# A change to a kernel

A Trainium2 kernel in Tile for eight cores. Each change is traced through the code before it is run; then its result is given, and at the end why.

## The inputs

From the reference program:

~~~python
kernel_name = 'mk_adj_resnorm_d2_adj_512_ea45e1'
~~~

The reference program's inputs, by name, type and shape, before any split over the cores:

~~~text
x: bfloat16 [3327, 512]
adj: bfloat16 [3327, 3327]
L0_gnn_W: bfloat16 [4, 512, 128]
L0_gnn_b: bfloat16 [4, 128]
L0_gnn_a_self: bfloat16 [4, 128]
L0_gnn_a_neigh: bfloat16 [4, 128]
L1_gnn_W_sa: bfloat16 [512, 512]
L1_gnn_a_sa: bfloat16 [1, 1024]
L1_gnn_W_gcnb: bfloat16 [512, 512]
L1_gnn_b_gcnb: bfloat16 [512]
L1_gnn_Wa: bfloat16 [1, 1024]
L1_gnn_ba: bfloat16 [1]
L1_gnn_Wb: bfloat16 [1, 1024]
L1_gnn_bb: bfloat16 [1]
~~~

## The kernel

This version passes the check below.

~~~python
from concourse import mybir
import concourse.bass as bass
from concourse.expressions import smin
from concourse.masks import make_identity
BF = mybir.dt.bfloat16
F32 = mybir.dt.float32
ALU = mybir.AluOpType
AF = mybir.ActivationFunctionType
ET = mybir.EngineType
GROUPS = [list(range(8))]
D = 512
H = 4
NR = 416
NJ = [128, 128, 128, 32]
OFF = [0, 128, 288, 256]
POOL_SLOTS = {0, 2, 4, 6, 9, 12, 14, 17, 19, 22}
def ti(s):
    return 3 * (s % 8) + s // 8 if s < 24 else s
def input_shard_spec():
    return {}
def kernel(tc, ins, outs):
    nc = tc.nc
    with tc.manual_schedule(engines={ET.PE, ET.Activation, ET.DVE, ET.Pool, ET.SP}):
        body(tc, nc, ins, outs[0])
def body(tc, nc, ins, out):
    x, adj = ins["x"], ins["adj"]
    pid = nc.partition_id()
    q0 = pid * 128
    ra = pid * 16 + 3072
    rb = smin(pid * 16 + 3200, 3311)
    ctx = []
    def open_pool(**k):
        p = tc.tile_pool(**k)
        ctx.append(p)
        return p.__enter__()
    cst = open_pool(name="cst", bufs=1)
    pp = open_pool(name="psum", bufs=8, space=bass.MemoryType.PSUM)
    work = open_pool(name="work", bufs=2)
    ppool = open_pool(name="ppool", bufs=10)
    def bank(dt=F32):
        return pp.tile([128, 512 if dt == F32 else 1024], dt, name="bank", tag="bank")
    warm = cst.tile([128, D], BF, name="warm")
    nc.vector.memset(warm[:], 0.0)
    A3 = cst.tile([128, 3328], BF, name="A3")
    nc.vector.memset(A3[:], 0.0)
    W0 = cst.tile([128, H, 4, 128], BF, name="W0")
    nc.scalar.dma_start(out=W0[:], in_=ins["L0_gnn_W"][:, :, :].rearrange("h (p c) o -> p h c o", c=4))
    sm = cst.tile([8, 128], BF, name="sm")
    brow = cst.tile([1, 2, D], BF, name="brow")
    Xo = cst.tile([128, 4, D], BF, name="Xo")
    nc.gpsimd.memset(Xo[:, 3, :], 0.0)
    xm = x[0:3072, :].rearrange("(j q) f -> q j f", j=3)
    am = adj[0:3072, :].rearrange("(j q) f -> q j f", j=3)
    nc.sync.dma_start(out=sm[0:4, :], in_=ins["L0_gnn_a_self"][:, :])
    nc.scalar.dma_start(out=sm[4:8, :], in_=ins["L0_gnn_a_neigh"][:, :])
    nc.sync.dma_start(out=Xo[:, 0:3, :], in_=xm[bass.ds(q0, 128), :, :])
    nc.sync.dma_start(out=Xo[0:16, 3, :], in_=x[bass.ds(ra, 16), :])
    nc.sync.dma_start(out=Xo[16:32, 3, :], in_=x[bass.ds(rb, 16), :])
    Ac = [cst.tile([128, 3, 1024 if cc < 3 else 256], BF, name=f"Ac{cc}", tag=f"big{cc}") for cc in range(4)]
    def load_a(eng, cc):
        lo, w = 1024 * cc, (1024 if cc < 3 else 255)
        eng.dma_start(out=Ac[cc][:, :, 0:w], in_=am[bass.ds(q0, 128), :, lo:lo + w])
    load_a(nc.sync, 0)
    nc.sync.dma_start(out=A3[0:16, 0:3327], in_=adj[bass.ds(ra, 16), :])
    nc.sync.dma_start(out=A3[16:32, 0:3327], in_=adj[bass.ds(rb, 16), :])
    nc.scalar.dma_start(out=brow[:, 0, :], in_=ins["L0_gnn_b"][:, :].rearrange("(a h) o -> a (h o)", a=1))
    ident = cst.tile([128, 128], BF, name="ident")
    make_identity(nc, ident[:])
    ones = cst.tile([128, 128], BF, name="ones")
    nc.vector.memset(ones[:], 1.0)
    bw = bank()
    def filler(k, n=512):
        for _ in range(k):
            nc.tensor.matmul(bw[:, 0:n], lhsT=warm[:, 0:128], rhs=warm[:, 0:n], start=True, stop=True)
    filler(12)
    mhalf = cst.tile([128, 1], F32, name="mhalf")
    nc.vector.memset(mhalf[:], -0.5)
    town = cst.tile([128, 4, H], F32, name="town")
    nc.vector.memset(town[:], 0.0)
    sown = cst.tile([128, 4, H], F32, name="sown")
    nc.vector.memset(sown[:], 0.0)
    A25 = cst.tile([128, 4, 128], BF, name="A25")
    nc.gpsimd.memset(A25[:], 0.0)
    def arow(s, j):
        if s == 25:
            return A25[:, j, :]
        if j == 3:
            return A3[:, 128 * s:128 * s + 128]
        return Ac[s // 8][:, j, 128 * (s % 8):128 * (s % 8) + 128]
    aT = cst.tile([128, 8], BF, name="aT")
    b = bank(BF)
    nc.tensor.transpose(b[:, 0:8], sm[:], ident[:8, :8])
    nc.vector.tensor_copy(aT[:], b[:, 0:8])
    def wT_mm(src):
        bs = []
        for h2 in range(2):
            b = bank(BF)
            for hi in range(2):
                for c in range(4):
                    nc.tensor.transpose(b[:, 512 * hi + 128 * c:512 * hi + 128 * c + 128], src(c, 2 * h2 + hi), ident[:])
            bs.append(b)
        return bs
    def wT_ev(bs, dst, engs):
        for h2, b in enumerate(bs):
            dv = dst[:, 2 * h2:2 * h2 + 2, :].rearrange("p a b -> p (a b)")
            if engs[h2] == 0:
                nc.vector.tensor_copy(dv, b[:])
            else:
                nc.scalar.copy(dv, b[:])
    W0T = cst.tile([128, 4, D], BF, name="W0T", tag="WT")
    wT_ev(wT_mm(lambda c, h: W0[:, h, c, :]), W0T, (0, 1))
    XT = cst.tile([128, 4, NR], BF, name="XT", tag="XT")
    for c2 in range(2):
        b = bank(BF)
        bv = b[:].rearrange("p (c n) -> p c n", c=2)
        for ci in range(2):
            for j in range(4):
                nc.tensor.transpose(bv[:, ci, OFF[j]:OFF[j] + NJ[j]], Xo[:, j, (2 * c2 + ci):D:4], ident[:, :NJ[j]])
        if c2 == 0:
            nc.vector.tensor_copy(XT[:, 0:2, :], bv[:, :, 0:NR])
        else:
            nc.scalar.copy(XT[:, 2:4, :], bv[:, :, 0:NR])
    filler(2, 384)
    b = bank()
    Wa = cst.tile([128, 4, 8], BF, name="Wa")
    bv = b[:, 0:32].rearrange("p (c k) -> p c k", c=4)
    for h in range(H):
        for c in range(4):
            nc.tensor.matmul(bv[:, c, h:8:4], lhsT=W0T[:, h, 128 * c:128 * c + 128], rhs=aT[:, h:8:4], start=True, stop=True)
    nc.vector.tensor_copy(Wa[:], bv)
    tall = cst.tile([128, 26, H], F32, name="tall")
    FA = [cst.tile([128, 8 if j < 3 else 2, 516], BF, name=f"FA{j}", tag=f"fa{j}") for j in range(4)]
    AT = cst.tile([128, 26, NR], BF, name="AT")
    abank = {}
    def build_mm(s0):
        b = bank(BF)
        bv = b[:].rearrange("p (c n) -> p c n", c=2)
        for si in range(2):
            for j in range(4):
                nc.tensor.transpose(bv[:, si, OFF[j]:OFF[j] + NJ[j]], arow(s0 + si, j), ident[:, :NJ[j]])
        abank[s0] = bv
    def build_ev(s0, eng):
        if eng == 0:
            nc.vector.tensor_copy(AT[:, s0:s0 + 2, :], abank[s0][:, :, 0:NR])
        else:
            nc.scalar.copy(AT[:, s0:s0 + 2, :], abank[s0][:, :, 0:NR])
    filler(2, 384)
    with tc.collective(replica_groups=GROUPS, shared_outs=[tall[:]] + [f[:] for f in FA], sems=5) as cc:
        sem = cc.sems
        b = bank()
        for j in range(4):
            for c in range(4):
                nc.tensor.matmul(b[:NJ[j], 8 * j:8 * j + 8], lhsT=XT[:, c, OFF[j]:OFF[j] + NJ[j]], rhs=Wa[:, c, :],
                                 start=c == 0, stop=c == 3)
        nc.vector.tensor_copy(town[:, 0:3, :], b[:, 0:24].rearrange("p (j h) -> p j h", h=8)[:, :, 4:8])
        nc.vector.tensor_copy(town[0:32, 3, :], b[0:32, 28:32])
        nc.vector.memset(Ac[1][0:1, 0, 0:2], 0.0)
        inc = cc.remote_dma_broadcast_einops(
            tall[:, 0:24, :].rearrange("p (r j) h -> p r (j h)", j=3), town[:, 0:3, :].rearrange("p j h -> p (j h)"),
            remote_sem=sem[0], repeat="R p f -> S p R f")
        inc += cc.remote_dma_broadcast_einops(tall[:, 24, :], town[0:16, 3, :], remote_sem=sem[0], repeat="R p f -> S (R p) f")
        inc += cc.remote_dma_broadcast_einops(tall[:, 25, :], town[16:32, 3, :], remote_sem=sem[0], repeat="R p f -> S (R p) f")
        nc.vector.tensor_copy(sown[:, 0:3, :], b[:, 0:24].rearrange("p (j h) -> p j h", h=8)[:, :, 0:4])
        nc.vector.tensor_copy(sown[0:32, 3, :], b[0:32, 24:28])
        wown = cst.tile([128, 4, H], F32, name="wown")
        nc.scalar.activation(wown[:], town[:], AF.Exp)
        u = cst.tile([128, H, NR], BF, name="u", tag="u")
        sB = cst.tile([128, NR], F32, name="sB", tag="sB")
        def own_s(h):
            b = bank()
            for c in range(4):
                nc.tensor.matmul(b[:, 0:NR], lhsT=Wa[:, c, h:h + 1].to_broadcast([128, 128]), rhs=XT[:, c, :], start=c == 0, stop=c == 3)
            if h < 3:
                nc.scalar.activation(u[:, h, :], b[:, 0:NR], AF.Exp, scale=0.8)
            else:
                nc.vector.tensor_copy(sB[:], b[:, 0:NR])
        finc = {}
        fbank = {}
        def feats_mm(j):
            n = NJ[j]
            b = bank()
            for c in range(4):
                nc.tensor.matmul(b[:n, :], lhsT=XT[:, c, OFF[j]:OFF[j] + n], rhs=W0[:, :, c, :], start=c == 0, stop=False)
            nc.tensor.matmul(b[:n, :], lhsT=ones[0:1, 0:n], rhs=brow[:, 0, :], start=False, stop=True)
            fbank[j] = b
        def feats(j):
            n = NJ[j]
            b = fbank[j]
            f = cst.tile([128, H, 129], BF, name=f"fo{j}", tag=f"fo{j}")
            nc.vector.tensor_tensor(f[:n, :, 0:128], b[:n, :].rearrange("p (h o) -> p h o", h=H),
                                    wown[:n, j, :].unsqueeze(2).to_broadcast([n, H, 128]), ALU.mult)
            nc.vector.tensor_copy(f[:n, :, 128:129], wown[:n, j, :].unsqueeze(2))
            fs = f[:].rearrange("p h o -> p (h o)")
            if j < 3:
                finc[j] = cc.remote_dma_broadcast_einops(FA[j][:], fs, remote_sem=sem[1 + j], repeat="R p f -> S p R f")
            else:
                i0 = cc.remote_dma_broadcast_einops(FA[3][:, 0, :], fs[0:16], remote_sem=sem[4], repeat="R p f -> S (R p) f")
                i0 += cc.remote_dma_broadcast_einops(FA[3][:, 1, :], fs[16:32], remote_sem=sem[4], repeat="R p f -> S (R p) f")
                finc[3] = i0
        own_s(3)
        own_s(0)
        build_mm(0)
        build_ev(0, 0)
        own_s(1)
        own_s(2)
        load_a(nc.sync, 1)
        build_mm(2)
        feats_mm(0)
        build_mm(4)
        feats_mm(1)
        build_mm(6)
        feats_mm(2)
        feats_mm(3)
        cc.wait_inc(sem[0], inc, acquire=[tall[:]])
        nt8 = cst.tile([128, 26, H], F32, name="nt8")
        nc.vector.tensor_scalar(nt8[:], tall[:], -0.8, None, ALU.mult)
        v = cst.tile([128, 26, H], F32, name="v")
        nc.scalar.activation(v[:], nt8[:], AF.Exp)
        acc = [bank() for _ in range(4)]
        accR = bank()
        def aslice(jn, h):
            q = 4 * jn + h
            return acc[q // 3], 129 * (q % 3)
        pend = []
        done = [0, 0]
        def flush():
            for (P, f) in pend:
                for h in range(H):
                    nc.tensor.matmul(accR[32 * h:32 * h + 32, 0:129], lhsT=P[:, h, OFF[3]:OFF[3] + 32], rhs=f[:, 129 * h:129 * h + 129],
                                     start=done[1] == 0, stop=done[1] == 25, tile_position=(0, 32 * h), skip_group_check=True)
                done[1] += 1
            pend.clear()
        def mm(s, P):
            f = FA[s // 8][:, s % 8, :]
            for jn in range(3):
                for h in range(H):
                    a, o = aslice(jn, h)
                    nc.tensor.matmul(a[:, o:o + 129], lhsT=P[:, h, OFF[jn]:OFF[jn] + 128], rhs=f[:, 129 * h:129 * h + 129],
                                     start=(done[0] == 0 and o == 0), stop=done[0] == 25, skip_group_check=True)
            done[0] += 1
            pend.append((P, f))
            if done[0] in (5, 10, 15, 20, 23, 26):
                flush()
        Ps, Pts, rrs = {}, {}, {}
        due = []
        WsT = cst.tile([128, 4, D], BF, name="WsT", tag="WT")
        Wsa = cst.tile([128, 4, D], BF, name="Wsa")
        aT1 = cst.tile([128, 24], BF, name="aT1")
        V = cst.tile([128, 4, 2], BF, name="V")
        def act_r(i):
            rrs[i] = work.tile([128, NR], F32, name="rr", bufs=3)
            nc.scalar.activation(rrs[i][:], sB[:], AF.Relu, bias=tall[:, ti(i), 3:4])
        def mask(i):
            P = ppool.tile([128, H, NR], BF, name="P", tag="P")
            eng = nc.gpsimd if i in POOL_SLOTS else nc.vector
            eng.tensor_tensor(P[:], Pts.pop(i)[:], AT[:, i, :].unsqueeze(1).to_broadcast([128, H, NR]), ALU.mult)
            Ps[i] = P
            due.append((i + (4 if i in POOL_SLOTS and i < 20 else 3 if i in POOL_SLOTS else 1), i))
            due.sort()
        def step(i):
            if i % 2 == 0 and i + 8 < 26:
                build_mm(i + 8)
            Pts[i] = work.tile([128, H, NR], BF, name="Pt", tag="Pt", bufs=4)
            if i + 1 < 26:
                act_r(i + 1)
            nc.scalar.activation(Pts[i][:, 3, :], rrs.pop(i)[:], AF.Exp, scale=0.8, bias=nt8[:, ti(i), 3:4])
            if i % 2 == 1 and i >= 3 and i + 5 < 26:
                build_ev(i + 5, 1)
            for h in range(3):
                nc.vector.tensor_scalar(Pts[i][:, h, :], u[:, h, :], v[:, ti(i), h:h + 1], None, ALU.max)
            if i > 0:
                mask(i - 1)
            if i in (1, 2, 3):
                feats(i)
            for _ in range(2):
                if i >= 5 and due and due[0][0] <= i - 1:
                    s_ = due.pop(0)[1]
                    mm(s_, Ps.pop(s_))
            if i == 20:
                wsb.append(wT_mm(lambda c, o: Wsa[:, c, 128 * o:128 * o + 128]))
            if i == 24:
                b = bank(BF)
                nc.tensor.transpose(b[:, 0:24], sm1[:], ident[:24, :24])
                nc.scalar.copy(aT1[:], b[:, 0:24])
        wsb = []
        act_r(0)
        step(0)
        feats(0)
        nc.vector.memset(Ac[2][0:1, 0, 0:2], 0.0)
        load_a(nc.sync, 2)
        load_a(nc.sync, 3)
        build_ev(2, 1)
        step(1)
        build_ev(4, 1)
        step(2)
        build_ev(6, 1)
        step(3)
        for j in range(4):
            cc.wait_inc(sem[1 + j], finc[j], acquire=[FA[j][:]])
    nc.vector.memset(Wsa[0:1, 0, 0:2], 0.0)
    nc.sync.dma_start(out=Wsa[:], in_=ins["L1_gnn_W_sa"][:, :].rearrange("(c p) f -> p c f", p=128))
    Wg = cst.tile([128, 4, D], BF, name="Wg")
    nc.sync.dma_start(out=Wg[:], in_=ins["L1_gnn_W_gcnb"][:, :].rearrange("(c p) f -> p c f", p=128))
    sm1 = cst.tile([24, 128], BF, name="sm1")
    nc.sync.dma_start(out=sm1[0:8, :], in_=ins["L1_gnn_a_sa"][:, :].rearrange("a (c p) -> (a c) p", p=128))
    nc.sync.dma_start(out=sm1[8:16, :], in_=ins["L1_gnn_Wa"][:, :].rearrange("a (c p) -> (a c) p", p=128))
    nc.sync.dma_start(out=sm1[16:24, :], in_=ins["L1_gnn_Wb"][:, :].rearrange("a (c p) -> (a c) p", p=128))
    nc.sync.dma_start(out=brow[:, 1, :], in_=ins["L1_gnn_b_gcnb"][:].rearrange("(a f) -> a f", a=1))
    bab = cst.tile([1, 2], BF, name="bab")
    nc.sync.dma_start(out=bab[:, 0:1], in_=ins["L1_gnn_ba"][:].rearrange("(a f) -> a f", a=1))
    nc.sync.dma_start(out=bab[:, 1:2], in_=ins["L1_gnn_bb"][:].rearrange("(a f) -> a f", a=1))
    for i in range(4, 26):
        step(i)
        if i == 11:
            nc.gpsimd.tensor_copy(A25[:, 0:3, 0:112], Ac[3][:, :, 128:240])
            nc.gpsimd.tensor_copy(A25[:, 0:3, 113:128], Ac[3][:, :, 240:255])
            nc.gpsimd.tensor_copy(A25[0:32, 3, 0:112], A3[0:32, 3200:3312])
            nc.gpsimd.tensor_copy(A25[0:32, 3, 113:128], A3[0:32, 3312:3327])
    mask(25)
    wT_ev(wsb[0], WsT, (1, 1))
    for _, s in due:
        mm(s, Ps.pop(s))
    b = bank()
    bv = b[:, 0:8].rearrange("p (c k) -> p c k", c=4)
    for c in range(4):
        for oc in range(4):
            nc.tensor.matmul(bv[:, c, :], lhsT=WsT[:, oc, 128 * c:128 * c + 128], rhs=aT1[:, oc:8:4], start=oc == 0, stop=oc == 3)
    vbank = bv
    def ln_a(y, p, eps):
        st = work.tile([128, 6], F32, name="st")
        nc.vector.bn_stats(st[p, :], y)
        return st, y, p, eps
    def ln_b(q):
        st, y, p, eps = q
        mv = work.tile([128, 2], F32, name="mv", bufs=3)
        nc.vector.bn_aggr(mv[p, :], st[p, :])
        rstd = work.tile([128, 1], F32, name="rstd", bufs=3)
        ve = work.tile([128, 1], F32, name="ve")
        nc.vector.tensor_scalar(ve[p, :], mv[p, 1:2], eps, None, ALU.add)
        nc.gpsimd.tensor_tensor(rstd[p, :], ve[p, :], mhalf[p, :], ALU.pow)
        return y, p, mv, rstd
    def ln_c(q, dst):
        y, p, mv, rstd = q
        nc.vector.tensor_scalar(dst, y, mv[p, 0:1], rstd[p, :], ALU.subtract, ALU.mult)
    at = cst.tile([128, 4, D], BF, name="at")
    def norm(j):
        rz = work.tile([128, H], F32, name="rz", bufs=4)
        if j < 3:
            h = 0
            while h < H:
                a, o = aslice(j, h)
                k = min(H - h, 3 - o // 129)
                nc.vector.reciprocal(rz[:, h:h + k], a[:, o + 128:o + 129 * k:129])
                h += k
            for h in range(H):
                a, o = aslice(j, h)
                if j == 0 and h >= 2:
                    nc.vector.tensor_scalar(at[:, j, 128 * h:128 * h + 128], a[:, o:o + 128], rz[:, h:h + 1], 0.0, ALU.mult, ALU.max)
                else:
                    nc.scalar.activation(at[:, j, 128 * h:128 * h + 128], a[:, o:o + 128], AF.Relu, scale=rz[:, h:h + 1])
        else:
            nc.vector.reciprocal(rz[:, 0:1], accR[:, 128:129])
            for h in range(H):
                nc.scalar.activation(at[0:32, 3, 128 * h:128 * h + 128], accR[32 * h:32 * h + 32, 0:128], AF.Relu,
                                     scale=rz[32 * h:32 * h + 32, 0:1])
    x1 = cst.tile([128, 4, D], BF, name="x1")
    nc.gpsimd.memset(x1[:, 3, :], 0.0)
    x1T = cst.tile([128, 4, NR], BF, name="x1T", tag="XT")
    XA = [cst.tile([128, 8 if j < 3 else 2, D], BF, name=f"XA{j}", tag=f"big{j}") for j in range(4)]
    sro = cst.tile([128, 4], F32, name="sro")
    nc.gpsimd.memset(sro[:], 0.0)
    sra = cst.tile([128, 26], F32, name="sra")
    with tc.collective(replica_groups=GROUPS, shared_outs=[sra[:]] + [t[:] for t in XA], sems=6) as cc:
        sem = cc.sems
        xinc = {}
        def send_x(j, k=0):
            if j == 0:
                cs = slice(256 * k, 256 * k + 256)
                xinc[0, k] = cc.remote_dma_broadcast_einops(XA[0][:, :, cs], x1[:, 0, cs], remote_sem=sem[1 + 4 * k], repeat="R p f -> S p R f")
            elif j < 3:
                xinc[j] = cc.remote_dma_broadcast_einops(XA[j][:], x1[:, j, :], remote_sem=sem[1 + j], repeat="R p f -> S p R f")
            else:
                i0 = cc.remote_dma_broadcast_einops(XA[3][:, 0, :], x1[0:16, 3, :], remote_sem=sem[4], repeat="R p f -> S (R p) f")
                i0 += cc.remote_dma_broadcast_einops(XA[3][:, 1, :], x1[16:32, 3, :], remote_sem=sem[4], repeat="R p f -> S (R p) f")
                xinc[3] = i0
        bsr = bank()
        ys = {}
        def y_add(j):
            n = NJ[j]
            ys[j] = work.tile([128, D], BF, name="y", bufs=3)
            nc.vector.tensor_tensor(ys[j][:n, :], at[:n, j, :], Xo[:n, j, :], ALU.add)
        def bn(j):
            ys[j] = ln_b(ln_a(ys[j][:NJ[j], :], slice(0, NJ[j]), 1e-5))
        def x_fin(j):
            n = NJ[j]
            ln_c(ys.pop(j), x1[:n, j, :])
            if j == 0:
                send_x(0, 0)
                send_x(0, 1)
            elif j == 1:
                send_x(1)
        def x_t(j):
            n = NJ[j]
            b = bank(BF)
            bv = b[:, 0:512].rearrange("p (c n) -> p c n", c=4)
            for c in range(4):
                nc.tensor.transpose(bv[:, c, 0:n], x1[:, j, 128 * c:128 * c + 128], ident[:, :n])
            nc.scalar.copy(x1T[:, :, OFF[j]:OFF[j] + n], bv[:, :, 0:n])
            for c in range(4):
                nc.tensor.matmul(bsr[:n, j:j + 1], lhsT=x1T[:, c, OFF[j]:OFF[j] + n], rhs=V[:, c, 1:2], start=c == 0, stop=c == 3)
        norm(0)
        norm(1)
        nc.scalar.copy(V[:], vbank)
        y_add(0)
        bn(0)
        norm(2)
        y_add(1)
        x_fin(0)
        bn(1)
        norm(3)
        x_t(0)
        y_add(2)
        x_fin(1)
        bn(2)
        x_t(1)
        y_add(3)
        x_fin(2)
        bn(3)
        x_t(2)
        x_fin(3)
        x_t(3)
        nc.vector.tensor_copy(sro[:, 0:3], bsr[:, 0:3])
        nc.vector.tensor_copy(sro[0:32, 3:4], bsr[0:32, 3:4])
        inc = cc.remote_dma_broadcast_einops(sra[:, 0:24].rearrange("p (r j) -> p r j", j=3), sro[:, 0:3], remote_sem=sem[0], repeat="R p f -> S p R f")
        inc += cc.remote_dma_broadcast_einops(sra[:, 24:25], sro[0:16, 3:4], remote_sem=sem[0], repeat="R p f -> S (R p) f")
        inc += cc.remote_dma_broadcast_einops(sra[:, 25:26], sro[16:32, 3:4], remote_sem=sem[0], repeat="R p f -> S (R p) f")
        send_x(2)
        send_x(3)
        cc.wait_inc(sem[0], inc, acquire=[sra[:]])
        for k in range(2):
            cc.wait_inc(sem[1 + 4 * k], xinc[0, k], acquire=[XA[0][:, :, 256 * k:256 * k + 256]])
        for j in range(1, 4):
            cc.wait_inc(sem[1 + j], xinc[j], acquire=[XA[j][:]])
    slB = cst.tile([128, NR], F32, name="slB", tag="sB")
    b = bank()
    for c in range(4):
        nc.tensor.matmul(b[:, 0:NR], lhsT=V[:, c, 0:1].to_broadcast([128, 128]), rhs=x1T[:, c, :], start=c == 0, stop=c == 3)
    nc.scalar.copy(slB[:], b[:, 0:NR])
    x1d = cst.tile([128, 4, D], BF, name="x1d")
    nc.vector.tensor_scalar(x1d[:, 0:3, :], x1[:, 0:3, :], 2.0, None, ALU.mult)
    nc.vector.tensor_scalar(x1d[0:32, 3, :], x1[0:32, 3, :], 2.0, None, ALU.mult)
    esum = cst.tile([128, NR], F32, name="esum")
    nc.gpsimd.memset(esum[:], 0.0)
    nsr = cst.tile([128, 2, 26], F32, name="nsr")
    nc.vector.tensor_scalar(nsr[:, 0, :], sra[:], -1.0, None, ALU.mult)
    nc.vector.tensor_scalar(nsr[:, 1, :], sra[:], -0.01, None, ALU.mult)
    CH = ((0, 288, (0, 1, 3)), (288, NR, (2,)))
    es = []
    def egroup(g):
        s0, ns = 4 * g, min(4, 26 - 4 * g)
        Eq = ppool.tile([128, H, NR], BF, name="Eq", tag="P")
        E1 = work.tile([128, H, NR], BF, name="E1", tag="Pt", bufs=4)
        E2 = work.tile([128, H, NR], BF, name="E2", tag="Pt", bufs=4)
        for k in range(ns):
            s = s0 + k
            nc.scalar.activation(E1[:, k, :], slB[:], AF.Exp, scale=-1.0, bias=nsr[:, 0, ti(s):ti(s) + 1])
            nc.scalar.activation(E2[:, k, :], slB[:], AF.Exp, scale=-0.01, bias=nsr[:, 1, ti(s):ti(s) + 1])
        nc.vector.tensor_tensor(E1[:, 0:ns, :], E1[:, 0:ns, :], E2[:, 0:ns, :], ALU.min)
        nc.vector.tensor_tensor(Eq[:, 0:ns, :], E1[:, 0:ns, :], AT[:, s0:s0 + ns, :], ALU.mult)
        for k in range(ns):
            nc.gpsimd.tensor_tensor(esum[:], esum[:], Eq[:, k, :], ALU.add)
            es.append(Eq[:, k, :])
    def xcol(s, c):
        return XA[s // 8][:, s % 8, 128 * c:128 * c + 128]
    tsT = cst.tile([128, 4, NR], BF, name="tsT", tag="u")
    uT = cst.tile([128, 4, NR], BF, name="uT")
    ab = cst.tile([128, 4, 2], F32, name="ab")
    gb = cst.tile([128, 4, D], BF, name="gb")
    rden = cst.tile([128, 4], F32, name="rden")
    ox = [None] * 4
    def gates(j):
        n = NJ[j]
        ns = slice(OFF[j], OFF[j] + n)
        b = bank()
        for c in range(4):
            nc.tensor.matmul(b[:n, 0:2], lhsT=tsT[:, c, ns], rhs=aT1[:, 8 + c:24:8], start=c == 0, stop=False)
        for c in range(4):
            nc.tensor.matmul(b[:n, 0:2], lhsT=x1T[:, c, ns], rhs=aT1[:, 12 + c:24:8], start=False, stop=False)
        nc.tensor.matmul(b[:n, 0:2], lhsT=ones[0:1, 0:n], rhs=bab[:], start=False, stop=True)
        nc.scalar.activation(ab[:n, j, :], b[:n, 0:2], AF.Tanh, scale=0.5)
        nc.vector.tensor_scalar(ab[:n, j, :], ab[:n, j, :], 0.5, 0.5, ALU.mult, ALU.add)
        g = bank()
        for c in range(4):
            nc.tensor.matmul(g[:n, :], lhsT=tsT[:, c, ns], rhs=Wg[:, c, :], start=c == 0, stop=False)
        nc.tensor.matmul(g[:n, :], lhsT=ones[0:1, 0:n], rhs=brow[:, 1, :], start=False, stop=True)
        nc.scalar.activation(gb[:n, j, :], g[:n, :], AF.Copy, scale=ab[:n, j, 1:2])
    def den(j):
        n = NJ[j]
        b = bank()
        nc.tensor.matmul(b[:n, 0:1], lhsT=esb[:, OFF[j]:OFF[j] + n], rhs=ones[:, 0:1], start=True, stop=True)
        nc.vector.tensor_scalar(rden[:n, j:j + 1], b[:n, 0:1], 1e-5, None, ALU.add)
        nc.vector.reciprocal(rden[:n, j:j + 1], rden[:n, j:j + 1])
        nc.vector.tensor_tensor(rden[:n, j:j + 1], rden[:n, j:j + 1], ab[:n, j, 0:1], ALU.mult)
    PIECES = {0: (0, 0, 128), 1: (1, 0, 128), 3: (3, 0, 32), 4: (2, 0, 64), 5: (2, 64, 64)}
    hhs, zs, lns = {}, {}, {}
    def hh_mm(k):
        j, p0, n = PIECES[k]
        hhs[k] = bank()
        for c in range(4):
            nc.tensor.matmul(hhs[k][p0:p0 + n, :], lhsT=uT[:, c, OFF[j] + p0:OFF[j] + p0 + n], rhs=Wsa[:, c, :], start=c == 0, stop=c == 3,
                             tile_position=(0, p0) if n == 64 else None)
    def o_z(k):
        j, p0, n = PIECES[k]
        p = slice(p0, p0 + n)
        z = work.tile([128, D], F32, name="z")
        nc.vector.scalar_tensor_tensor(z[p, :], hhs[k][p, :], rden[p, j:j + 1], gb[p, j, :], ALU.mult, ALU.add)
        sg = work.tile([128, D], BF, name="sg")
        nc.scalar.activation(sg[p, :], z[p, :], AF.Tanh, scale=0.5)
        zs[k] = sg
    def o_y(k):
        j, p0, n = PIECES[k]
        p = slice(p0, p0 + n)
        y = work.tile([128, D], BF, name="y", bufs=3)
        nc.vector.tensor_tensor(y[p, :], zs[k][p, :], x1d[p, j, :], ALU.add)
        lns[k] = ln_b(ln_a(y[p, :], p, 4e-5))
    oxt = {}
    def o_c(k):
        j, p0, n = PIECES[k]
        if j not in oxt:
            oxt[j] = cst.tile([128, D], BF, name=f"ox{j}", tag=f"fo{j}")
        ln_c(lns[k], oxt[j][p0:p0 + n, :])
    def agg(lo, hi, rhs, slots, accs):
        for s in slots:
            for c in range(4):
                nc.tensor.matmul(accs[c][:, 0:hi - lo], lhsT=xcol(s, c), rhs=rhs(s)[:, lo:hi], start=s == 0, stop=s == 25)
    def evac(dst, lo, hi, accs, engs):
        for c in range(4):
            if engs[c] == 0:
                nc.vector.tensor_copy(dst[:, c, lo:hi], accs[c][:, 0:hi - lo])
            else:
                nc.scalar.copy(dst[:, c, lo:hi], accs[c][:, 0:hi - lo])
    at_rhs = lambda s: AT[:, s, :]
    e_rhs = lambda s: es[s]
    accT = [bank() for _ in range(4)]
    for half in range(2):
        for s in range(8):
            for c in (2 * half, 2 * half + 1):
                nc.tensor.matmul(accT[c][:, 0:NR], lhsT=xcol(s, c), rhs=AT[:, s, :], start=s == 0, stop=False)
    for s in range(8, 26):
        for c in range(4):
            nc.tensor.matmul(accT[c][:, 0:NR], lhsT=xcol(s, c), rhs=AT[:, s, :], start=False, stop=s == 25)
    for g in range(4):
        egroup(g)
    evac(tsT, 0, NR, accT, (0, 0, 0, 0))
    for g in range(4, 7):
        egroup(g)
    esb = cst.tile([128, NR], BF, name="esb")
    nc.gpsimd.tensor_copy(esb[:], esum[:])
    accE = [bank() for _ in range(4)]
    agg(0, 288, e_rhs, range(18), accE)
    gates(0)
    gates(1)
    agg(0, 288, e_rhs, range(18, 26), accE)
    evac(uT, 0, 288, accE, (0, 1, 0, 1))
    gates(3)
    gates(2)
    for j in (0, 1, 3, 2):
        den(j)
    OA = [cst.tile([128, 8 if j < 3 else 2, D], BF, name=f"OA{j}", tag=f"fa{j}") for j in range(4)]
    om = out[0:3072, :].rearrange("(j r p) f -> j p r f", r=8, j=3, p=128)
    with tc.collective(replica_groups=GROUPS, shared_outs=[t[:] for t in OA], sems=5) as cc:
        sem = cc.sems
        def send_o(k):
            j, p0, n = PIECES[k]
            o = oxt[j]
            if j < 3:
                i0 = cc.remote_dma_broadcast_einops(OA[j][p0:p0 + n], o[p0:p0 + n], remote_sem=sem[min(k, 2) if k < 3 else k - 1], repeat="R p f -> S p R f")
                cc.wait_inc(sem[min(k, 2) if k < 3 else k - 1], i0, acquire=[OA[j][p0:p0 + n]])
                nc.sync.dma_start(out=om[j][p0:p0 + n], in_=OA[j][p0:p0 + n])
            else:
                i0 = cc.remote_dma_broadcast_einops(OA[3][:, 0, :], o[0:16], remote_sem=sem[2], repeat="R p f -> S (R p) f")
                i0 += cc.remote_dma_broadcast_einops(OA[3][:, 1, :], o[16:32], remote_sem=sem[2], repeat="R p f -> S (R p) f")
                cc.wait_inc(sem[2], i0, acquire=[OA[3][:]])
                nc.sync.dma_start(out=out[3072:3200, :], in_=OA[3][:, 0, :])
                nc.sync.dma_start(out=out[3200:3312, :], in_=OA[3][0:112, 1, :])
                nc.sync.dma_start(out=out[3312:3327, :], in_=OA[3][113:128, 1, :])
        hh_mm(0)
        hh_mm(1)
        hh_mm(3)
        accE = [bank() for _ in range(4)]
        agg(288, 352, e_rhs, range(26), accE)
        o_z(0)
        o_z(1)
        o_y(0)
        o_z(3)
        o_y(1)
        o_c(0)
        send_o(0)
        o_y(3)
        o_c(1)
        send_o(1)
        o_c(3)
        send_o(3)
        evac(uT, 288, 352, accE, (0, 1, 0, 1))
        accE = [bank() for _ in range(4)]
        agg(352, NR, e_rhs, range(8), accE)
        hh_mm(4)
        agg(352, NR, e_rhs, range(8, 26), accE)
        o_z(4)
        o_y(4)
        o_c(4)
        send_o(4)
        evac(uT, 352, NR, accE, (0, 1, 0, 1))
        hh_mm(5)
        o_z(5)
        o_y(5)
        o_c(5)
        send_o(5)
    for p in reversed(ctx):
        p.__exit__(None, None, None)
~~~

## The check

Each version is built for the chip and then run in the instruction-level simulator with its race detector on. The run must end, and the outputs must be finite and agree with the reference within bounds. A version can fail by a data race, a semaphore race, a deadlock, NaN or inf, wrong values, a read of memory that it has not written, or a refusal by the build. The simulator fills memory that was never written with NaN and refuses most reads of bytes that still belong to an earlier tile. Tile gives a tile its slot at its first write; tiles of one tag take their slots in the order in which the code first writes them, while other ready work may be reordered; a deadlock over slots is found when the kernel is built.

## Change 1, to the kernel above

~~~diff
--- before.py
+++ after.py
@@ -354,7 +354,7 @@
                 h += k
             for h in range(H):
                 a, o = aslice(j, h)
-                if j == 0 and h >= 2:
+                if j == 0 and h == 3:
                     nc.vector.tensor_scalar(at[:, j, 128 * h:128 * h + 128], a[:, o:o + 128], rz[:, h:h + 1], 0.0, ALU.mult, ALU.max)
                 else:
                     nc.scalar.activation(at[:, j, 128 * h:128 * h + 128], a[:, o:o + 128], AF.Relu, scale=rz[:, h:h + 1])
@@ -419,15 +419,25 @@
         bn(1)
         norm(3)
         x_t(0)
+        filler(4)
         y_add(2)
         x_fin(1)
         bn(2)
         x_t(1)
+        filler(2)
         y_add(3)
         x_fin(2)
         bn(3)
         x_t(2)
         x_fin(3)
+        for k in range(2):
+            cc.wait_inc(sem[1 + 4 * k], xinc[0, k], acquire=[XA[0][:, :, 256 * k:256 * k + 256]])
+        accT = [bank() for _ in range(4)]
+        def a_half(half):
+            for s in range(8):
+                for c in (2 * half, 2 * half + 1):
+                    nc.tensor.matmul(accT[c][:, 0:NR], lhsT=XA[0][:, s, 128 * c:128 * c + 128], rhs=AT[:, s, :], start=s == 0, stop=False)
+        a_half(0)
         x_t(3)
         nc.vector.tensor_copy(sro[:, 0:3], bsr[:, 0:3])
         nc.vector.tensor_copy(sro[0:32, 3:4], bsr[0:32, 3:4])
@@ -436,40 +446,47 @@
         inc += cc.remote_dma_broadcast_einops(sra[:, 25:26], sro[16:32, 3:4], remote_sem=sem[0], repeat="R p f -> S (R p) f")
         send_x(2)
         send_x(3)
+        slB = cst.tile([128, NR], F32, name="slB", tag="sB")
+        esl = cst.tile([128, NR], BF, name="esl")
+        b = bank()
+        for c in range(4):
+            nc.tensor.matmul(b[:, 0:NR], lhsT=V[:, c, 0:1].to_broadcast([128, 128]), rhs=x1T[:, c, :], start=c == 0, stop=c == 3)
+        nc.scalar.activation(esl[:], b[:, 0:NR], AF.Exp, scale=-0.01)
+        nc.vector.tensor_copy(slB[:], b[:, 0:NR])
         cc.wait_inc(sem[0], inc, acquire=[sra[:]])
-        for k in range(2):
-            cc.wait_inc(sem[1 + 4 * k], xinc[0, k], acquire=[XA[0][:, :, 256 * k:256 * k + 256]])
         for j in range(1, 4):
             cc.wait_inc(sem[1 + j], xinc[j], acquire=[XA[j][:]])
-    slB = cst.tile([128, NR], F32, name="slB", tag="sB")
-    b = bank()
-    for c in range(4):
-        nc.tensor.matmul(b[:, 0:NR], lhsT=V[:, c, 0:1].to_broadcast([128, 128]), rhs=x1T[:, c, :], start=c == 0, stop=c == 3)
-    nc.scalar.copy(slB[:], b[:, 0:NR])
+    nsr = cst.tile([128, 26], F32, name="nsr")
+    nc.vector.tensor_scalar(nsr[:], sra[:], -1.0, None, ALU.mult)
+    esr = cst.tile([128, 26], F32, name="esr")
+    nc.scalar.activation(esr[:], sra[:], AF.Exp, scale=-0.01)
     x1d = cst.tile([128, 4, D], BF, name="x1d")
-    nc.vector.tensor_scalar(x1d[:, 0:3, :], x1[:, 0:3, :], 2.0, None, ALU.mult)
-    nc.vector.tensor_scalar(x1d[0:32, 3, :], x1[0:32, 3, :], 2.0, None, ALU.mult)
     esum = cst.tile([128, NR], F32, name="esum")
-    nc.gpsimd.memset(esum[:], 0.0)
-    nsr = cst.tile([128, 2, 26], F32, name="nsr")
-    nc.vector.tensor_scalar(nsr[:, 0, :], sra[:], -1.0, None, ALU.mult)
-    nc.vector.tensor_scalar(nsr[:, 1, :], sra[:], -0.01, None, ALU.mult)
     CH = ((0, 288, (0, 1, 3)), (288, NR, (2,)))
     es = []
-    def egroup(g):
+    e1s = {}
+    def e_act(g):
         s0, ns = 4 * g, min(4, 26 - 4 * g)
+        e1s[g] = work.tile([128, H, NR], BF, name="E1", tag="Pt", bufs=4)
+        for k in range(ns):
+            t_ = ti(s0 + k)
+            nc.scalar.activation(e1s[g][:, k, :], slB[:], AF.Exp, scale=-1.0, bias=nsr[:, t_:t_ + 1])
+    def e_dve(g):
+        s0, ns = 4 * g, min(4, 26 - 4 * g)
+        E1 = e1s.pop(g)
         Eq = ppool.tile([128, H, NR], BF, name="Eq", tag="P")
-        E1 = work.tile([128, H, NR], BF, name="E1", tag="Pt", bufs=4)
         E2 = work.tile([128, H, NR], BF, name="E2", tag="Pt", bufs=4)
         for k in range(ns):
-            s = s0 + k
-            nc.scalar.activation(E1[:, k, :], slB[:], AF.Exp, scale=-1.0, bias=nsr[:, 0, ti(s):ti(s) + 1])
-            nc.scalar.activation(E2[:, k, :], slB[:], AF.Exp, scale=-0.01, bias=nsr[:, 1, ti(s):ti(s) + 1])
+            t_ = ti(s0 + k)
+            nc.vector.tensor_scalar(E2[:, k, :], esl[:], esr[:, t_:t_ + 1], None, ALU.mult)
         nc.vector.tensor_tensor(E1[:, 0:ns, :], E1[:, 0:ns, :], E2[:, 0:ns, :], ALU.min)
         nc.vector.tensor_tensor(Eq[:, 0:ns, :], E1[:, 0:ns, :], AT[:, s0:s0 + ns, :], ALU.mult)
         for k in range(ns):
-            nc.gpsimd.tensor_tensor(esum[:], esum[:], Eq[:, k, :], ALU.add)
             es.append(Eq[:, k, :])
+            if s0 + k == 1:
+                nc.gpsimd.tensor_tensor(esum[:], es[0], es[1], ALU.add)
+            elif s0 + k > 1:
+                nc.gpsimd.tensor_tensor(esum[:], esum[:], Eq[:, k, :], ALU.add)
     def xcol(s, c):
         return XA[s // 8][:, s % 8, 128 * c:128 * c + 128]
     tsT = cst.tile([128, 4, NR], BF, name="tsT", tag="u")
@@ -541,31 +558,20 @@
                 nc.scalar.copy(dst[:, c, lo:hi], accs[c][:, 0:hi - lo])
     at_rhs = lambda s: AT[:, s, :]
     e_rhs = lambda s: es[s]
-    accT = [bank() for _ in range(4)]
-    for half in range(2):
-        for s in range(8):
-            for c in (2 * half, 2 * half + 1):
-                nc.tensor.matmul(accT[c][:, 0:NR], lhsT=xcol(s, c), rhs=AT[:, s, :], start=s == 0, stop=False)
+    a_half(1)
     for s in range(8, 26):
         for c in range(4):
             nc.tensor.matmul(accT[c][:, 0:NR], lhsT=xcol(s, c), rhs=AT[:, s, :], start=False, stop=s == 25)
-    for g in range(4):
-        egroup(g)
-    evac(tsT, 0, NR, accT, (0, 0, 0, 0))
-    for g in range(4, 7):
-        egroup(g)
+    e_act(0)
+    for g in range(7):
+        if g < 6:
+            e_act(g + 1)
+        e_dve(g)
+    nc.vector.tensor_scalar(x1d[:, 0:3, :], x1[:, 0:3, :], 2.0, None, ALU.mult)
+    nc.vector.tensor_scalar(x1d[0:32, 3, :], x1[0:32, 3, :], 2.0, None, ALU.mult)
+    evac(tsT, 0, NR, accT, (0, 1, 0, 1))
     esb = cst.tile([128, NR], BF, name="esb")
     nc.gpsimd.tensor_copy(esb[:], esum[:])
-    accE = [bank() for _ in range(4)]
-    agg(0, 288, e_rhs, range(18), accE)
-    gates(0)
-    gates(1)
-    agg(0, 288, e_rhs, range(18, 26), accE)
-    evac(uT, 0, 288, accE, (0, 1, 0, 1))
-    gates(3)
-    gates(2)
-    for j in (0, 1, 3, 2):
-        den(j)
     OA = [cst.tile([128, 8 if j < 3 else 2, D], BF, name=f"OA{j}", tag=f"fa{j}") for j in range(4)]
     om = out[0:3072, :].rearrange("(j r p) f -> j p r f", r=8, j=3, p=128)
     with tc.collective(replica_groups=GROUPS, shared_outs=[t[:] for t in OA], sems=5) as cc:
@@ -584,28 +590,44 @@
                 nc.sync.dma_start(out=out[3072:3200, :], in_=OA[3][:, 0, :])
                 nc.sync.dma_start(out=out[3200:3312, :], in_=OA[3][0:112, 1, :])
                 nc.sync.dma_start(out=out[3312:3327, :], in_=OA[3][113:128, 1, :])
+        def e_pass(lo, hi, slots, first=True):
+            if first:
+                accE.clear()
+                accE.extend(bank() for _ in range(4))
+            agg(lo, hi, e_rhs, slots, accE)
+        accE = []
+        e_pass(0, 128, range(26))
+        evac(uT, 0, 128, accE, (0, 1, 0, 1))
+        gates(0)
+        den(0)
         hh_mm(0)
+        e_pass(128, 288, range(26))
+        o_z(0)
+        o_y(0)
+        o_c(0)
+        send_o(0)
+        evac(uT, 128, 288, accE, (0, 1, 0, 1))
+        gates(1)
+        den(1)
         hh_mm(1)
+        gates(3)
+        den(3)
         hh_mm(3)
-        accE = [bank() for _ in range(4)]
-        agg(288, 352, e_rhs, range(26), accE)
-        o_z(0)
+        gates(2)
+        den(2)
+        e_pass(288, 352, range(26))
         o_z(1)
-        o_y(0)
         o_z(3)
         o_y(1)
-        o_c(0)
-        send_o(0)
         o_y(3)
         o_c(1)
         send_o(1)
         o_c(3)
         send_o(3)
         evac(uT, 288, 352, accE, (0, 1, 0, 1))
-        accE = [bank() for _ in range(4)]
-        agg(352, NR, e_rhs, range(8), accE)
+        e_pass(352, NR, range(8))
         hh_mm(4)
-        agg(352, NR, e_rhs, range(8, 26), accE)
+        e_pass(352, NR, range(8, 26), False)
         o_z(4)
         o_y(4)
         o_c(4)
~~~

### Trace

1. The hunks, in order.
   - `norm`: the DVE branch narrows from `h >= 2` to `h == 3`, so block h=2 of j=0 moves to ACT.
   - x section: `filler(4)` and `filler(2)` are added, and they write PSUM tile `bw` (tag "bank", bufs=8). The waits on sem[1] and sem[5] move up. Four `accT` banks and `a_half(0)` are added, reading XA[0] and AT.
   - `slB` moves into the collective, and `esl` (832 B per partition) is new.
   - `nsr` shrinks, `esr` is new, and the memset of `esum` goes.
   - `egroup` splits into `e_act` and `e_dve` (tags "Pt" and "P").
   - `accT` is finished by `a_half(1)`, and its evacuation is shared with ACT.
   - The last section uses `e_pass` with four banks per call, and gates, den and hh_mm are interleaved.

2. `norm`: for j=0, h=2, `aslice` gives q=2, so acc[0] at offset 258. The ACT Relu with `scale=rz[:, 2:3]` reads PSUM and writes SBUF, which is legal. The reciprocal covers `rz` 0:3 in its first trip (k = min(4, 3)) and column 3 in the second. The operand is written before use.

3. `filler` writes `bw[:, 0:n]`, and `bw = bank()` is called once, near the top. In the old code its last accessor is the second `filler(2, 384)`, before the first collective. The new calls put the last accessor after `x_t(1)`. A tile's release depends on all its accessors, so `bw` now holds one of the eight slots across the whole attention phase. Do the other seven suffice there?

4. Early part: `build_mm(2)`, `feats_mm(0)`, `build_mm(4)`, `feats_mm(1)`, `build_mm(6)`, `feats_mm(2)`, `feats_mm(3)` make seven live banks, eight with `bw`. `step(0)` then calls `build_mm(8)`, so PE needs a ninth. `feats(0)` on DVE reads fbank[0] and waits on no later PE work, so a slot comes free. `build_ev(2, 1)` on ACT frees another. No cycle arises here.

5. Middle part. Step 5 pops (2,1) and (4,0), and the first `mm` writes all four acc banks (q//3 = 0..3). By then 8 is evacuated (step 3), and 10 is evacuated by ACT ahead of anything that depends on this mm. Step 6 pops slot 3, and step 7 pops 2 and 5. Then done[0]=5, and `flush` first writes accR. Live: bw, acc×4, accR, which is six. Build s is written in step s-8 and evacuated in step s-5, so at most two builds live together. The sum reaches exactly eight, for example at step 8 with 14 and 16. It fits with nothing spare.

6. Late part. Build 24 is written in step 16 and evacuated in step 19 (`i + 5 = 24`). Step 20 runs `wsb.append(wT_mm(...))`, which writes two banks. Live: bw, acc×4, accR, wsb×2 = 8. The wsb banks are read only by `wT_ev(wsb[0], WsT, (1, 1))`, placed after the loop and after `mask(25)`. Both reads are on ACT.

7. Step 24: `b = bank(BF)`, `nc.tensor.transpose(b[:, 0:24], sm1[:], ...)`, `nc.scalar.copy(aT1[:], b[:, 0:24])`. Before the change this was the eighth live bank (acc×4, accR, wsb×2, b). Now it is the ninth. Which release could feed it?
   - acc and accR: their readers are in `norm`, after the final `mm` calls and `flush` at done=26. Those matmuls stand behind this transpose on PE.
   - bw: its remaining writers are the new fillers, also behind the transpose on PE.
   - wsb: its readers are the two ACT copies of `wT_ev`, behind `nc.scalar.copy(aT1...)` on ACT, and that copy needs the transpose.

   All three paths lead back to the transpose when PE and ACT keep code order.

8. Can ACT move `wT_ev` ahead of the aT1 copy? Its inputs are ready and WsT's slot (tag "WT", after W0T) has long been free, so only order holds it. `body` runs under `tc.manual_schedule(engines={ET.PE, ET.Activation, ET.DVE, ET.Pool, ET.SP})`, which names every engine involved. That reads as a request to keep the written order, though its definition is not printed. If ready ACT work could overtake, two slots would come free and the kernel would continue. With written order, the cycle is closed and the build finds it.

9. The rest, briefly: the early waits. `send_x(0, 0)` and `send_x(0, 1)` are issued in `x_fin(0)`, before the wait on sem[1] and sem[5]. No core needs a later message before sending these, so no cross-core cycle appears. `a_half(0)` reads XA[0] columns 0:256, inside the acquired range, and writes accT[0] and accT[1]. `a_half(1)` starts accT[2] and accT[3] with `start=s == 0`. Each c has its own bank, so no `first_mm` clears another group's bits.

10. `esl` is Exp(-0.01·sl) and `esr` is Exp(-0.01·sr), so E2 is their product. That equals the old exponential of the sum apart from bf16 rounding. `esum` is first written by es[0]+es[1] at s0+k == 1, before any read, so losing the memset leaves no unwritten bytes. "Pt" holds E1(g), E1(g+1) and E2(g), three of four slots. Seven Eq tiles fit ten "P" slots.

11. Last section: `accE = []` precedes the first `e_pass`. `e_pass(128, 288)` has four banks plus hhs[0]. `e_pass(288, 352)` has four plus hhs[1] and hhs[3]. By then `bw` is released, so eight suffice. `uT` 0:128 is evacuated before `hh_mm(0)`, and 128:288 (j=1 and the 32 columns of j=3) before `hh_mm(1)` and `hh_mm(3)`. `den` reads `ab` after `gates` and `esb` after its copy. `gates(2)` reads only tsT and x1T, both complete. No fault here.

12. Weighing: one fault stands. The late fillers keep `bw` alive, and the step-24 transpose asks for a ninth bank while every release sits behind it on PE or ACT. It is met when slots are assigned, before any value is computed. The doubt is whether ACT work may overtake under the manual schedule. The forecast is a deadlock over PSUM slots, found by the build.

Verdict before the run: it deadlocks (chance of passing: 14 in 100).

### Result

The version deadlocked.

~~~text
concourse.bass_interp.DeadlockException: Deadlock detected!
Tile bank_1093 (needed by I-1094, InstMatmult from kernel.py::283) is waiting for a slot of tag 'bank' (without tag= or offset=, a tile's tag is its name) of pool 'psum' (bufs=8); all of that tag's slots are held by bank_145, bank_364, bank_365, bank_366, bank_367, bank_368, bank_971, bank_980.
If the tiles on a line above must be live at the same time, raise bufs= for their tag or give some of them another tag.
Core 0, ins I-1095, InstTensorCopy from kernel.py::284 deadlocked waiting for instruction I-1094, InstMatmult from kernel.py::283 to complete in instruction I-1095
Core 0, ins I-1097, InstActivation from kernel.py::266 deadlocked waiting for instruction I-1095, InstTensorCopy from kernel.py::284 to start in instruction I-1097
Core 0, ins I-1103, InstMatmult from kernel.py::238 deadlocked waiting for instruction I-1094, InstMatmult from kernel.py::283 to start in instruction I-1103
Core 0, ins I-1104, InstMatmult from kernel.py::238 deadlocked waiting for instruction I-1103, InstMatmult from kernel.py::238 to start in instruction I-1104
Core 0, ins I-1105, InstMatmult from kernel.py::238 deadlocked waiting for instruction I-1104, InstMatmult from kernel.py::238 to start in instruction I-1105
Core 0, ins I-1108, InstMatmult from kernel.py::238 deadlocked waiting for instruction I-1106, InstMatmult from /opt
~~~

## Trying a fix

Step 7 found this. `bank_1093`, written by I-1094, is likely the `aT1` bank; `bank_145` likely `bw`, `bank_364` to `bank_368` acc and accR, `bank_971` and `bank_980` wsb. The late fillers need their own tile, first written after the `norm` calls.

~~~diff
--- before.py
+++ after.py
@@ -420,4 +420,5 @@
         norm(3)
         x_t(0)
+        bw = bank()
         filler(4)
         y_add(2)
~~~

`filler` looks up `bw` at each call, so the first tile ends before the first collective and step 24 gets the eighth slot. The new tile is first written behind `norm(0)` to `norm(3)`, whose reads free acc and accR without later PE work. With bsr, a transpose bank and two accT banks it makes at most five. The remaining risk is a fault in the reordered second half, such as the early waits or `e_pass`, which this deadlock hid. Chance of passing: 84 in 100.

The patched version passed the check.

The run confirms that a fresh `bw` for the late fillers ends the deadlock, and the check found no second fault behind it; the patched version was not run on a chip. The patch cures the fault for the check. It keeps every line of change 1. Placing `wT_ev(wsb[0], WsT, (1, 1))` before the `aT1` copy would also free slots, but no run tested that.

## Why change 1 failed

Tile's release rule keeps a slot until the last accessor of its tile is done, and the check's text says that a slot is taken at the first write. Before the change the last filler came before the first collective, so `bw` was released by then and the transpose in `step(24)` took the eighth slot.

On a chip. The build stops while the instructions are being ordered, so no program exists and nothing reaches a chip.

The trace in hindsight. The forecast was right, by the true cause. Step 7 decided it, on the counts of steps 5 and 6, which hold when recounted.

Step 1 is false in "`e_pass` with four banks per call": of five calls four allocate, and `e_pass(352, NR, range(8, 26), False)` allocates none. Step 1 is also false in "`accT` is finished by `a_half(1)`": that call only starts accT[2] and accT[3], with `stop=False`, and the loop `for s in range(8, 26)` finishes all four. Step 11 is false in "`gates(2)` reads only tsT and x1T": it also reads `aT1`, `ones`, `bab`, `Wg` and `brow`. None of these touches the fault, and the patched version passed with those lines as they were.

Step 8 rested on a guess about `tc.manual_schedule`, whose body is not printed. The message settles it for ACT: the later activation waits for the `aT1` copy to start.

To carry over. When a change adds a late access to a tile that was allocated once and used only early, count the tag's live slots over the whole span up to that new last accessor. Wherever the count exceeds the slots of the tag, check that some release does not stand behind the waiting instruction.
